# A change to a kernel

A Trainium2 kernel in Tile for eight cores. Each change is traced through the code before it is run; then its result is given, and at the end why.

## The inputs

From the reference program:

~~~python
kernel_name = 'mk_seq_postln_d1_jaxref_r4_eefe30'
_drawn_inputs = setup_float32
def setup_float32(seed: int=0):
    np.random.seed(seed)
    _w = jnp.asarray
    def _L0_attn_setup():
        import jax, jax.numpy as jnp
        import numpy as np
        D_MODEL = 512
        NUM_HEADS = 16
        HEAD_DIM = D_MODEL // NUM_HEADS
        LAYER_IDX = 0
        NUM_LAYERS = 13
        REINIT_LAMBDA = 0.8
        def _heads(t, B, S):
            return t.reshape(B, S, NUM_HEADS, HEAD_DIM).transpose(0, 2, 1, 3)
        key = jax.random.key(0)
        ks = jax.random.split(key, 8)
        B, S = (2, 512)
        x = jax.random.normal(ks[0], (B, S, D_MODEL), dtype=jnp.float32)
        init = 1.0 / np.sqrt(D_MODEL)
        def w(k):
            return jax.random.uniform(k, (D_MODEL, D_MODEL), dtype=jnp.float32, minval=-init, maxval=init)
        lam_init = REINIT_LAMBDA * ((LAYER_IDX + 1) / NUM_LAYERS)
        return {'x': x, 'q1_w': w(ks[1]), 'k1_w': w(ks[2]), 'q2_w': w(ks[3]), 'k2_w': w(ks[4]), 'v_w': w(ks[5]), 'o_w': w(ks[6]), 'lambda_param': jnp.full((NUM_HEADS,), lam_init, dtype=jnp.float32)}
    _L0_attn_in = _L0_attn_setup()
    def _L0_ffn_setup():
        import jax, jax.numpy as jnp
        import numpy as np
        D_MODEL = 512
        HIDDEN = int(2 * D_MODEL * 4 / 3)
        def ternary_quant(w):
            s = jnp.mean(jnp.abs(w))
            q = jnp.clip(jnp.round(w / s), -1.0, 1.0) * s
            return w + jax.lax.stop_gradient(q - w)
        key = jax.random.key(0)
        k0, k1, k2, k3 = jax.random.split(key, 4)
        x = jax.random.normal(k0, (4, 1024, D_MODEL), dtype=jnp.float32)
        std_in = 1.0 / np.sqrt(D_MODEL)
        std_h = 1.0 / np.sqrt(HIDDEN)
        w1 = jax.random.uniform(k1, (HIDDEN, D_MODEL), jnp.float32, -std_in, std_in)
        w3 = jax.random.uniform(k2, (HIDDEN, D_MODEL), jnp.float32, -std_in, std_in)
        w2 = jax.random.uniform(k3, (D_MODEL, HIDDEN), jnp.float32, -std_h, std_h)
        return {'x': x, 'w1': w1, 'w3': w3, 'w2': w2}
    _L0_ffn_in = _L0_ffn_setup()
    _d = {'L0_attn_x': _L0_attn_in['x'], 'L0_attn_q1_w': _L0_attn_in['q1_w'], 'L0_attn_k1_w': _L0_attn_in['k1_w'], 'L0_attn_q2_w': _L0_attn_in['q2_w'], 'L0_attn_k2_w': _L0_attn_in['k2_w'], 'L0_attn_v_w': _L0_attn_in['v_w'], 'L0_attn_o_w': _L0_attn_in['o_w'], 'L0_attn_lambda_param': _L0_attn_in['lambda_param'], 'L0_ffn_w1': _L0_ffn_in['w1'], 'L0_ffn_w3': _L0_ffn_in['w3'], 'L0_ffn_w2': _L0_ffn_in['w2']}
    _x0 = _d['L0_attn_x']
    _d['L0_attn_x'] = jax.random.normal(jax.random.fold_in(jax.random.key(0), 1), (2, 1024, 512), dtype=_x0.dtype)
    del _x0
    return _d
def setup_float32(seed=0):
    import zlib
    import numpy as np
    out = dict(_drawn_inputs(seed))
    spreads = {'L0_attn_lambda_param': (0.0615384615957737, 0.6)}
    factors = {'L0_attn_q1_w': 8.0,
     'L0_attn_k1_w': 7.967,
     'L0_attn_q2_w': 8.0,
     'L0_attn_k2_w': 8.0,
     'L0_attn_v_w': 4.791,
     'L0_attn_o_w': 4.723}
    for name, (base, spread) in spreads.items():
        noise = np.random.default_rng([zlib.crc32(name.encode()), seed]).standard_normal(out[name].shape)
        drawn = base * np.exp(spread * noise) if base else spread * noise
        out[name] = jnp.asarray(drawn.astype(out[name].dtype))
    for name, factor in factors.items():
        out[name] = (out[name] * factor).astype(out[name].dtype)
    return out
def setup_inputs():
    return {k: jnp.asarray(v).astype(jnp.bfloat16) for k, v in setup_float32(0).items()}
~~~

## The kernel

This version passes the check below.

~~~python
import math
from concourse import mybir
from concourse.masks import make_identity
from concourse.kernels.custom_comms.mesh import (
    tile_mesh_allgather_device,
    tile_mesh_alltoall_device,
)
F32 = mybir.dt.float32
BF = mybir.dt.bfloat16
F16 = mybir.dt.float16
I32 = mybir.dt.int32
U16 = mybir.dt.uint16
ACT = mybir.ActivationFunctionType
ALU = mybir.AluOpType
AX = mybir.AxisListType
GROUPS = [list(range(8))]
ALL = ("core_a", "core_b", "hbm")
EPS = 1e-5
SCALE = 32.0 ** -0.5
SHIFT = 271.0
PROBE = 0.85
SPREAD = 1.25 / (14560.0 * 65536.0**2)
TINY = 1e-36
NW = 1365 * 512
HT = 11
W13 = HT * 128
W2 = HT * 64
WTOT = W13 + W2 + 512
R_LO = math.exp(-78.0)
R_HI = math.exp(74.0)
def input_shard_spec():
    return {
        "L0_attn_x": (None, ALL, None),
        "L0_attn_q1_w": (ALL, None),
        "L0_attn_k1_w": (ALL, None),
        "L0_attn_q2_w": (ALL, None),
        "L0_attn_k2_w": (ALL, None),
        "L0_attn_v_w": (ALL, None),
        "L0_attn_o_w": (None, ("core_a", "core_b")),
        "L0_attn_lambda_param": (ALL,),
        "L0_ffn_w1": (None, ALL),
        "L0_ffn_w3": (None, ALL),
        "L0_ffn_w2": (ALL, None),
    }
def kernel(tc, ins, outs):
    nc = tc.nc
    x = ins["L0_attn_x"]
    out = outs[0]
    ET = mybir.EngineType
    with (
        tc.sbuf_pool(name="const", bufs=1) as cp,
        tc.sbuf_pool(name="work", bufs=2) as wp,
        tc.sbuf_pool(name="pbuf", bufs=6) as pp,
        tc.psum_pool(name="psS", bufs=2) as psS,
        tc.psum_pool(name="psA", bufs=1) as psA,
        tc.psum_pool(name="psG", bufs=2) as psG,
        tc.manual_schedule(engines={ET.PE, ET.Activation, ET.DVE}),
    ):
        def step(pe=0.0, act=0.0, dve=0.0, banks=0, hold=-1, need=0, dep=False, free=False, delay=0.0):
            return dict(
                pe=pe, act=act, dve=dve, banks=banks, hold=hold, need=need, dep=dep, free=free,
                delay=delay,
            )
        def bank(shape, dt=F32, name="g"):
            return psG.tile(shape, dt, tag="g", name=name)
        def allgather(dst, src):
            tile_mesh_allgather_device(
                tc, dst, src, "R p f -> S p R f", replica_groups=GROUPS
            )
        ident = cp.tile([128, 128], BF, name="ident")
        make_identity(nc, ident[:])
        x_sb = cp.tile([128, 2, 512], BF, name="x_sb")
        nc.sync.dma_start(out=x_sb[:, 0, :], in_=x[0, :, :])
        wq = cp.tile([128, 512], BF, name="wq")
        wk = cp.tile([128, 512], BF, name="wk")
        wv = cp.tile([64, 512], BF, name="wv")
        for w, names in ((wk, ("k1", "k2")), (wq, ("q1", "q2"))):
            for s, nm in enumerate(names):
                (nc.scalar if w is wk else nc.sync).dma_start(
                    out=w[64 * s : 64 * s + 64, :], in_=ins[f"L0_attn_{nm}_w"][:, :]
                )
        nc.sync.dma_start(out=x_sb[:, 1, :], in_=x[1, :, :])
        nc.scalar.dma_start(out=wv[:], in_=ins["L0_attn_v_w"][:, :])
        w13 = cp.tile([128, HT, 128], BF, name="w13")
        w2n = cp.tile([64, HT * 128], BF, name="w2n")
        won = cp.tile([128, 4, 128], BF, name="won")
        WqT = cp.tile([128, 4, 128], BF, name="WqT")
        WkT = cp.tile([128, 4, 128], BF, name="WkT")
        WvT = cp.tile([128, 4, 64], BF, name="WvT")
        warm = cp.tile([1, 1], F32, name="warm")
        nc.vector.memset(warm[:], 0.0)
        nc.scalar.activation(out=warm[:], in_=warm[:], func=ACT.Exp)
        dense = cp.tile([128, 512], BF, name="dense")
        nc.vector.memset(dense[:], 0.0)
        def keep_warm(ps, n):
            for _ in range(n):
                nc.tensor.matmul(out=ps, lhsT=dense[:, 0:128], rhs=dense[:], start=True, stop=True)
        def transposed(dst, src, n, width):
            pt = bank([128, n, width], BF)
            for t in range(n):
                nc.tensor.transpose(
                    out=pt[:, t, :], in_=src[:, t * 128 : t * 128 + 128], identity=ident[0:width, 0:width]
                )
            nc.vector.tensor_copy(out=dst, in_=pt[:])
        xT = []
        def gather_x(b):
            own = cp.tile([128, 4, 128], BF, name=f"xTo{b}")
            transposed(own[:], x_sb[:, b, :], 4, 128)
            every = cp.tile([128, 8, 512], BF, name=f"xT{b}")
            allgather(every[:], own[:].rearrange("p a b -> p (a b)"))
            xT.append(every)
        gather_x(0)
        transposed(WkT[:], wk[:], 4, 128)
        transposed(WqT[:], wq[:], 4, 128)
        transposed(WvT[:], wv[:], 4, 64)
        wps = psS.tile([128, 2, 512], F32, tag="S", name="S")
        keep_warm(wps[:, 0, :], 3)
        sq = cp.tile([128, 512], BF, name="sq")
        norms = cp.tile([128, 3], F32, name="norms")
        for i, w in enumerate((wk[:], wq[:], x_sb[:, 0, :])):
            nc.scalar.activation(
                out=sq[:], in_=w, func=ACT.Square, accum_out=norms[:, i : i + 1]
            )
        other = cp.tile([128, 128], BF, name="other")
        onesb = cp.tile([128, 128], BF, name="onesb")
        nc.vector.memset(onesb[:], 1.0)
        ones32 = cp.tile([128, 128], F32, name="ones32")
        nc.gpsimd.memset(ones32[:], 1.0)
        nc.vector.memset(other[:], 0.0)
        for i in range(4):
            j = i ^ 1
            nc.vector.memset(other[32 * i : 32 * i + 32, 32 * j : 32 * j + 32], 1.0)
        spread = cp.tile([128, 4], F32, name="spread")
        terms = cp.tile([128, 2], BF, name="terms")
        nc.vector.tensor_tensor(out=terms[:, 0:1], in0=norms[:, 0:1], in1=norms[:, 1:2], op=ALU.mult)
        nc.vector.tensor_copy(out=terms[:, 1:2], in_=norms[:, 2:3])
        pv = bank([128, 2])
        nc.tensor.matmul(out=pv[:, 0:1], lhsT=other[:], rhs=terms[:, 0:1], start=True, stop=True)
        nc.tensor.matmul(out=pv[:, 1:2], lhsT=onesb[:], rhs=terms[:, 1:2], start=True, stop=True)
        keep_warm(wps[:, 0, :], 2)
        nc.vector.memset(w13[:, :, 0:128:64], 0.0)
        nc.vector.memset(w13[:, HT - 1, :], 0.0)
        nc.vector.memset(w2n[:, 0:1], 0.0)
        nc.vector.memset(w2n[:, 1365:], 0.0)
        nc.vector.memset(won[:, :, 0:1], 0.0)
        for i, nm in ((0, "L0_ffn_w1"), (1, "L0_ffn_w3")):
            w = ins[nm]
            nc.sync.dma_start(
                out=w13[:, 0:10, i * 64 : i * 64 + 64],
                in_=w[0:1280, :].rearrange("(t p) d -> p t d", p=128),
            )
            nc.sync.dma_start(
                out=w13[0:85, 10, i * 64 : i * 64 + 64], in_=w[1280:1365, :]
            )
        nc.sync.dma_start(out=w2n[:, 0:1365], in_=ins["L0_ffn_w2"][:, :])
        nc.sync.dma_start(
            out=won[:], in_=ins["L0_attn_o_w"][:, :].rearrange("(t p) d -> p t d", p=128)
        )
        lam = cp.tile([128, 2], BF, name="lam")
        nc.sync.dma_start(
            out=lam[:], in_=ins["L0_attn_lambda_param"][:].partition_broadcast(128)
        )
        hmask = cp.tile([128, 2], F32, name="hmask")
        kbias = cp.tile([128, 2], F32, name="kbias")
        qbias = cp.tile([128, 2], F32, name="qbias")
        nmask = cp.tile([128, 2], F32, name="nmask")
        for t in (hmask, kbias, qbias, nmask):
            nc.vector.memset(t[:], 0.0)
        for h in range(2):
            for s in range(2):
                own = 64 * s + 32 * h
                aug = 64 * s + 32 - 32 * h
                nc.vector.memset(hmask[own : own + 32, h : h + 1], 1.0)
                nc.vector.memset(kbias[aug : aug + 2, h : h + 1], 1.0)
                nc.vector.memset(qbias[aug : aug + 2, h : h + 1], -SHIFT)
                nc.vector.memset(qbias[aug : aug + 1, h : h + 1], 0.0)
                nc.vector.memset(nmask[aug : aug + 1, h : h + 1], -1.0)
        ident16 = cp.tile([128, 128], F16, name="ident16")
        nc.vector.tensor_copy(out=ident16[:], in_=ident[:])
        eye = cp.tile([128, 32], F16, name="eye")
        for i in range(4):
            r = slice(32 * i, 32 * i + 32)
            nc.vector.tensor_scalar(
                out=eye[r, :], in0=ident[r, r], scalar1=PROBE, scalar2=None, op0=ALU.mult
            )
        nc.vector.tensor_copy(out=spread[:, 1:3], in_=pv[:])
        nc.vector.scalar_tensor_tensor(
            out=spread[:, 3:4], in0=spread[:, 2:3], scalar=spread[:, 1:2], in1=spread[:, 2:3],
            op0=ALU.mult, op1=ALU.mult,
        )
        nc.vector.tensor_scalar(
            out=spread[:, 3:4], in0=spread[:, 3:4], scalar1=SPREAD, scalar2=-0.5, op0=ALU.mult, op1=ALU.add
        )
        nc.vector.tensor_scalar(
            out=spread[:, 3:4], in0=spread[:, 3:4], scalar1=1.0, scalar2=220.0, op0=ALU.max, op1=ALU.min
        )
        nc.vector.tensor_scalar(
            out=qbias[:], in0=qbias[:], scalar1=spread[:, 3:4], scalar2=None, op0=ALU.mult
        )
        mpos = []
        for i in range(5):
            t = cp.tile([128, 4, 128], F16, name=f"mpos{i}")
            nc.gpsimd.memset(t[:], 0.0)
            mpos.append(t)
        maxima = mpos[4]
        neglam = cp.tile([128, 2], F32, name="neglam")
        neghalf = cp.tile([128, 1], F32, name="neghalf")
        nc.vector.memset(neghalf[:], -0.5)
        qT, kT, Vb, probe = {}, {}, {}, {}
        for b in range(2):
            for h in range(2):
                kT[b, h] = cp.tile([128, 1024], F16, name=f"kT{b}{h}")
                qT[b, h] = cp.tile([128, 2, 512], F16, name=f"qT{b}{h}")
            probe[b] = cp.tile([128, 128], F16, name=f"probe{b}")
            Vb[b] = cp.tile([128, 8, 2, 64], BF, name=f"V{b}")
            nc.gpsimd.memset(Vb[b][:, :, :, 32:64], 1.0)
        def new_acc():
            return [psA.tile([128, 512], F32, tag=f"acc{r}", name=f"acc{r}") for r in range(2)]
        def split(dst, src, bias, h, eng):
            if eng is nc.scalar:
                nc.scalar.activation(
                    out=dst, in_=src, func=ACT.Identity, scale=hmask[:, h : h + 1], bias=bias[:, h : h + 1]
                )
            else:
                eng.tensor_scalar(
                    out=dst, in0=src, scalar1=hmask[:, h : h + 1], scalar2=bias[:, h : h + 1],
                    op0=ALU.mult, op1=ALU.add,
                )
        def project(ps, W, b, half, chunks=range(4)):
            xv = xT[b][:].rearrange("p r (c t) -> p r c t", c=4)
            for dc in chunks:
                nc.tensor.matmul(
                    out=ps,
                    lhsT=W[:, dc, :],
                    rhs=xv[:, 4 * half : 4 * half + 4, dc, :],
                    start=dc == 0,
                    stop=dc == 3,
                )
        def keys(b, h, hf):
            return kT[b, h][:, hf * 512 : hf * 512 + 512]
        def extremes(ext, ps, hf):
            nc.vector.tensor_reduce(out=ext[:, 0, hf : hf + 1], in_=ps, axis=AX.X, op=ALU.max)
            nc.vector.tensor_reduce(out=ext[:, 1, hf : hf + 1], in_=ps, axis=AX.X, op=ALU.min)
        def probes(b, lim, keys64):
            for i in range(2):
                nc.vector.tensor_scalar(
                    out=probe[b][:, 32 * i : 32 * i + 32], in0=eye[:], scalar1=lim[:, i : i + 1],
                    scalar2=None, op0=ALU.mult,
                )
            nc.vector.tensor_copy(out=probe[b][:, 64:128], in_=keys64)
        def stand_in(b, qh, heads):
            mp = mpos.pop()
            for h in heads:
                for s in range(2):
                    rows = slice(64 * s + 32 * h, 64 * s + 32 * h + 32)
                    pm = bank([128, 4, 128])
                    for t in range(4):
                        nc.tensor.matmul(
                            out=pm[:, t, :],
                            lhsT=qT[b, h][rows, qh, t * 128 : t * 128 + 128],
                            rhs=probe[b][rows, :],
                            start=True,
                            stop=True,
                        )
                    nc.vector.tensor_reduce(
                        out=mp[:, :, 32 - 32 * h + 64 * s], in_=pm[:], axis=AX.X, op=ALU.max
                    )
                    yield step(pe=0.28, dve=0.6, banks=1, need=1, dep=h == heads[-1] and s == 1)
            pt = bank([128, 4, 128])
            for t in range(4):
                nc.tensor.matmul(
                    out=pt[:, t, :], lhsT=mp[:, t, :], rhs=ident16[:], start=True, stop=True
                )
            for h in heads:
                qv = qT[b, h][:, qh, :]
                nc.vector.scalar_tensor_tensor(
                    out=qv, in0=pt[:].rearrange("p a b -> p (a b)"), scalar=nmask[:, h : h + 1], in1=qv,
                    op0=ALU.mult, op1=ALU.add,
                )
            yield step(pe=0.3, dve=0.6 * len(heads), banks=1)
        def fold(out, src, op):
            t = wp.tile([128, 512], F16, name="fold")
            nc.vector.tensor_tensor(out=t[:], in0=src[:, 0:512], in1=src[:, 512:1024], op=op)
            nc.vector.tensor_tensor(out=t[:, 0:256], in0=t[:, 0:256], in1=t[:, 256:512], op=op)
            nc.vector.tensor_reduce(out=out, in_=t[:, 0:256], axis=AX.X, op=op)
        def proj_k(b):
            raw = wp.tile([128, 1024], F16, name="kraw")
            for hf in range(2):
                ps = bank([128, 512])
                project(ps[:], WkT, b, hf, (0, 1))
                yield step(pe=0.53, banks=1, hold=None)
                project(ps[:], WkT, b, hf, (2, 3))
                nc.vector.tensor_copy(out=raw[:, hf * 512 : hf * 512 + 512], in_=ps[:])
                yield step(pe=0.53, dve=0.6, free=True, need=1)
            for h in range(2):
                split(kT[b, h][:], raw[:], kbias, h, nc.gpsimd)
            lim = wp.tile([128, 2], F32, name="lim")
            fold(lim[:, 0:1], raw, ALU.max)
            yield step(dve=0.9)
            fold(lim[:, 1:2], raw, ALU.min)
            yield step(dve=0.9)
            probes(b, lim, raw[:, 0:64])
            yield step(dve=0.6)
        def proj_q(b, qh):
            ps = bank([128, 512])
            project(ps[:], WqT, b, qh, (0, 1))
            yield step(pe=0.53, banks=1, hold=None)
            project(ps[:], WqT, b, qh, (2, 3))
            raw = wp.tile([128, 512], F16, name="qraw")
            nc.vector.tensor_copy(out=raw[:], in_=ps[:])
            for h in range(2):
                split(qT[b, h][:, qh, :], raw[:], qbias, h, nc.gpsimd)
            yield step(pe=0.53, dve=0.6, free=True, delay=2.0)
        def first_projections():
            ext = wp.tile([128, 2, 2], F32, name="ext")
            kp = new_acc()
            for hf in range(2):
                project(kp[hf][:], WkT, 0, hf)
                split(keys(0, 0, hf), kp[hf][:], kbias, 0, nc.scalar)
                extremes(ext, kp[hf][:], hf)
            ps = psS.tile([128, 2, 512], F32, tag="S", name="S")
            project(ps[:, 0, :], WqT, 0, 0)
            lim = wp.tile([128, 2], F32, name="lim")
            for i, op in ((0, ALU.max), (1, ALU.min)):
                nc.vector.tensor_tensor(
                    out=lim[:, i : i + 1], in0=ext[:, i, 0:1], in1=ext[:, i, 1:2], op=op
                )
            probes(0, lim, kp[0][:, 0:64])
            split(qT[0, 0][:, 0, :], ps[:, 0, :], qbias, 0, nc.scalar)
            split(qT[0, 1][:, 0, :], ps[:, 0, :], qbias, 1, nc.scalar)
            values = proj_v(0)
            next(values)
            gather_x(1)
            for hf in range(2):
                split(keys(0, 1, hf), kp[hf][:], kbias, 1, nc.scalar)
            for _ in stand_in(0, 0, [0]):
                pass
            for _ in values:
                pass
        def proj_v(b):
            xv = xT[b][:].rearrange("p r (c t) -> p r c t", c=4)
            if b == 0:
                ps = psS.tile([128, 2, 512], F32, tag="S", name="S")
                ps = ps[:, 0, :].rearrange("p (r a b) -> p r a b", r=8, a=2)
            else:
                ps = bank([128, 8, 2, 32])
            for r in range(8):
                for dc in range(4):
                    nc.tensor.matmul(
                        out=ps[:, r].rearrange("p a b -> p (a b)"),
                        lhsT=xv[:, r, dc, :],
                        rhs=WvT[:, dc, :],
                        start=dc == 0,
                        stop=dc == 3,
                    )
                if b and r == 3:
                    yield step(pe=0.5, banks=1, hold=None)
            yield step(pe=0.5, banks=1 - b, hold=None)
            nc.vector.tensor_copy(out=Vb[b][:, :, :, 0:32], in_=ps[:])
            yield step(dve=0.6, free=True)
        def s_mm(b, h, qh, R, ps=None):
            qt, kt = qT[b, h], kT[b, h]
            if ps is None:
                ps = psS.tile([128, 2, 512], F32, tag="S", name="S")
            for s in range(2):
                for c in range(2):
                    k0 = R * 128 + 64 * c
                    nc.tensor.matmul(
                        out=ps[64 * c : 64 * c + 64, s, :],
                        lhsT=kt[64 * s : 64 * s + 64, k0 : k0 + 64],
                        rhs=qt[64 * s : 64 * s + 64, qh, :],
                        start=True,
                        stop=True,
                    )
            return ps
        def pv_mm(b, h, R, acc, p):
            for r in range(2):
                for s in range(2):
                    nc.tensor.matmul(
                        out=acc[r][64 * s : 64 * s + 64, :],
                        lhsT=Vb[b][64 * r : 64 * r + 64, R, h, :],
                        rhs=p[64 * r : 64 * r + 64, s, :],
                        start=R == 0,
                        stop=R == 7,
                    )
        def evac(acc):
            c0 = wp.tile([128, 512], F32, name="c0")
            nc.scalar.activation(out=c0[:], in_=acc[0][:], func=ACT.Copy)
            c = wp.tile([128, 512], BF, name="c")
            nc.vector.scalar_tensor_tensor(
                out=c[:], in0=acc[1][:], scalar=TINY, in1=c0[:], op0=ALU.add, op1=ALU.add
            )
            return c
        rall = cp.tile([128, 8, 4, 2], F32, name="rall")
        def normalise(b, h, qh, c, send):
            pt = bank([128, 4, 2, 64])
            for j in range(4):
                nc.tensor.matmul(
                    out=pt[:, j].rearrange("p a b -> p (a b)"),
                    lhsT=c[:, j * 128 : j * 128 + 128],
                    rhs=ident[:],
                    start=True,
                    stop=True,
                )
            rr = rall[:, b * 4 + h * 2 + qh]
            nc.vector.reciprocal(out=rr, in_=pt[:, :, :, 32])
            t1 = wp.tile([128, 4, 2, 32], F32, name="t1")
            nc.vector.tensor_tensor(
                out=t1[:],
                in0=pt[:, :, :, 0:32],
                in1=rr.unsqueeze(3).broadcast_to([128, 4, 2, 32]),
                op=ALU.mult,
            )
            nc.vector.scalar_tensor_tensor(
                out=send[:, 4 * qh : 4 * qh + 4, h * 32 : h * 32 + 32],
                in0=t1[:, :, 1, :],
                scalar=neglam[:, h : h + 1],
                in1=t1[:, :, 0, :],
                op0=ALU.mult,
                op1=ALU.add,
            )
            yield step(pe=0.28, dve=0.75, banks=1, hold=0.5)
        Wall = cp.tile([128, 8, WTOT], BF, name="Wall")
        svec = cp.tile([128, 4], F32, name="svec")
        cs = cp.tile([128, 1], F32, name="cs")
        hs1 = cp.tile([128, 1], F32, name="hs1")
        sta = cp.tile([128, 8, 4], F32, name="sta")
        def wstats():
            st = cp.tile([128, 4], F32, name="st")
            nc.gpsimd.memset(st[:], 0.0)
            aw13 = wp.tile([128, HT, 128], BF, name="aw13")
            aw2 = wp.tile([64, HT * 128], BF, name="aw2")
            nc.vector.tensor_scalar(
                out=aw13[:].bitcast(U16), in0=w13[:].bitcast(U16), scalar1=0x7FFF, scalar2=None,
                op0=ALU.bitwise_and,
            )
            nc.vector.tensor_scalar(
                out=aw2[:].bitcast(U16), in0=w2n[:].bitcast(U16), scalar1=0x7FFF, scalar2=None,
                op0=ALU.bitwise_and,
            )
            yield step(dve=0.9, dep=True)
            pw = bank([128, 2])
            for t in range(HT):
                nc.tensor.matmul(
                    out=pw[:, 0:1], lhsT=aw13[:, t, :], rhs=onesb[:, 0:1], start=t == 0, stop=t == HT - 1
                )
            for t in range(HT):
                nc.tensor.matmul(
                    out=pw[:, 1:2], lhsT=aw2[:, t * 128 : t * 128 + 128], rhs=onesb[0:64, 0:1],
                    start=t == 0, stop=t == HT - 1,
                )
            for r, i, k in ((slice(0, 64), 0, 0), (slice(64, 128), 1, 0), (slice(0, 128), 2, 1)):
                nc.vector.tensor_copy(out=st[r, i : i + 1], in_=pw[r, k : k + 1])
            allgather(sta[:], st[:])
            yield step(pe=1.0, dve=0.2, banks=1, need=1, dep=True, delay=5.0)
        def weights():
            pst = bank([128, 8, 4])
            nc.tensor.matmul(
                out=pst[:].rearrange("p a b -> p (a b)"),
                lhsT=ones32[:],
                rhs=sta[:].rearrange("p a b -> p (a b)"),
                start=True,
                stop=True,
            )
            tot = cp.tile([128, 4], F32, name="tot")
            nc.vector.tensor_reduce(
                out=tot[:], in_=pst[:].rearrange("p a b -> p b a"), axis=AX.X, op=ALU.add
            )
            nc.vector.tensor_scalar(
                out=svec[:], in0=tot[:], scalar1=1.0 / NW, scalar2=None, op0=ALU.mult
            )
            sneg = cp.tile([128, 4], F32, name="sneg")
            nc.vector.tensor_scalar(
                out=sneg[:], in0=svec[:], scalar1=-1.0, scalar2=None, op0=ALU.mult
            )
            sinv = cp.tile([128, 4], F32, name="sinv")
            nc.vector.reciprocal(out=sinv[:, 0:3], in_=svec[:, 0:3])
            nc.vector.tensor_scalar(
                out=hs1[:], in0=svec[:, 0:1], scalar1=0.5, scalar2=None, op0=ALU.mult
            )
            nc.vector.tensor_scalar(
                out=cs[:],
                in0=hs1[:],
                scalar1=svec[:, 1:2],
                scalar2=svec[:, 2:3],
                op0=ALU.mult,
                op1=ALU.mult,
            )
            yield step(pe=0.1, dve=0.9, banks=1, hold=0.1)
            mine = cp.tile([128, WTOT], BF, name="mine")
            def quant(ap, np_, i):
                nc.vector.tensor_scalar(
                    out=ap, in0=ap, scalar1=sneg[0:np_, i : i + 1], scalar2=svec[0:np_, i : i + 1],
                    op0=ALU.max, op1=ALU.min,
                )
                nc.vector.tensor_scalar(
                    out=ap, in0=ap, scalar1=sinv[0:np_, i : i + 1], scalar2=192.0,
                    op0=ALU.mult, op1=ALU.add,
                )
            quant(w13[:, :, 0:64], 128, 0)
            quant(w13[:, :, 64:128], 128, 1)
            yield step(dve=1.4)
            quant(w2n[:], 64, 2)
            yield step(dve=1.1, need=1, dep=True)
            for lo, hi in ((0, 4), (4, 8), (8, HT)):
                pt = bank([128, hi - lo, 128], BF)
                for t in range(lo, hi):
                    nc.tensor.transpose(out=pt[:, t - lo, :], in_=w13[:, t, :], identity=ident[:])
                nc.vector.tensor_scalar(
                    out=mine[:, lo * 128 : hi * 128],
                    in0=pt[:].rearrange("p a b -> p (a b)"),
                    scalar1=-192.0, scalar2=None, op0=ALU.add,
                )
                yield step(pe=0.35, dve=0.35, banks=1, need=1)
            pt = bank([128, HT, 64], BF)
            for t in range(HT):
                nc.tensor.transpose(
                    out=pt[:, t, :], in_=w2n[:, t * 128 : t * 128 + 128], identity=ident[0:64, 0:64]
                )
            nc.vector.tensor_scalar(
                out=mine[:, W13 : W13 + W2],
                in0=pt[:].rearrange("p a b -> p (a b)"),
                scalar1=-192.0, scalar2=None, op0=ALU.add,
            )
            yield step(pe=0.45, dve=0.45, banks=1, need=1)
            pt = bank([128, 4, 128], BF)
            for t in range(4):
                nc.tensor.transpose(out=pt[:, t, :], in_=won[:, t, :], identity=ident[:])
            nc.vector.tensor_copy(
                out=mine[:, W13 + W2 :], in_=pt[:].rearrange("p a b -> p (a b)")
            )
            allgather(Wall[:], mine[:])
            yield step(pe=0.35, dve=0.35, banks=1)
        def norm_scale(y):
            st6 = wp.tile([128, 6], F32, name="st6")
            mv = wp.tile([128, 2], F32, name="mv")
            nc.vector.bn_stats(out=st6[:], in_=y)
            nc.vector.bn_aggr(out=mv[:], in_=st6[:])
            ve = wp.tile([128, 1], F32, name="ve")
            nc.vector.tensor_scalar(
                out=ve[:], in0=mv[:, 1:2], scalar1=EPS, scalar2=None, op0=ALU.add
            )
            rs = wp.tile([128, 1], F32, name="rs")
            nc.gpsimd.tensor_tensor(out=rs[:], in0=ve[:], in1=neghalf[:], op=ALU.pow)
            return mv, rs
        def norm_apply(y, o, mv, rs):
            nc.vector.tensor_scalar(
                out=o, in0=y, scalar1=mv[:, 0:1], scalar2=rs[:], op0=ALU.subtract, op1=ALU.mult
            )
        def norm_apply_act(y, o, mv, rs):
            nb = wp.tile([128, 1], F32, name="nb")
            nc.vector.scalar_tensor_tensor(
                out=nb[:], in0=mv[:, 0:1], scalar=-1.0, in1=rs[:], op0=ALU.mult, op1=ALU.mult
            )
            nc.scalar.activation(out=o, in_=y, func=ACT.Identity, scale=rs[:], bias=nb[:])
        def tail(b, recv, last):
            def pair(n):
                if not last:
                    return [bank([128, n, 128]) for _ in range(2)]
                t = psS.tile([128, 2, 512], F32, tag="S", name="S")
                return [t[:, i, 0 : n * 128].rearrange("p (a b) -> p a b", a=n) for i in range(2)]
            def warm(n):
                if last:
                    keep_warm(accs[0][:], n)
            if last:
                accs = new_acc()
            po = bank([128, 512])
            nc.tensor.matmul(out=po[:], lhsT=ident[:], rhs=x_sb[:, b, :], start=True, stop=False)
            warm(8)
            yield step(pe=0.27, banks=1, hold=None, need=1)
            pt = bank([128, 4, 128], BF)
            for j in range(4):
                nc.tensor.transpose(
                    out=pt[:, j, :],
                    in_=recv[:, 2 * j : 2 * j + 2, :].rearrange("p a b -> p (a b)"),
                    identity=ident[:],
                )
            aT = wp.tile([128, 4, 128], BF, name="aT")
            nc.vector.tensor_copy(out=aT[:], in_=pt[:])
            warm(2)
            yield step(pe=0.3, dve=0.35, banks=1, dep=True)
            for j in range(4):
                nc.tensor.matmul(
                    out=po[:], lhsT=aT[:, j, :], rhs=Wall[:, 2 * j, W13 + W2 :], start=False, stop=j == 3
                )
                if j == 1:
                    yield step(pe=0.53)
            mv, rs = norm_scale(po[:])
            if last:
                check_ranges()
            warm(9)
            yield step(pe=0.53, dve=0.9, dep=True, delay=0.9)
            x1b = wp.tile([128, 512], BF, name="x1b")
            if last:
                norm_apply(po[:, 0:256], x1b[:, 0:256], mv, rs)
                norm_apply_act(po[:, 256:512], x1b[:, 256:512], mv, rs)
            else:
                norm_apply(po[:], x1b[:], mv, rs)
            yield step(dve=0.72, dep=True, free=True, need=1)
            x1T = wp.tile([128, 8, 128], BF, name="x1T")
            for g in range(2):
                pt = bank([128, 4, 128], BF)
                for r in range(4):
                    for c in range(2):
                        nc.tensor.transpose(
                            out=pt[64 * c : 64 * c + 64, r, :],
                            in_=x1b[:, (4 * g + r) * 64 : (4 * g + r) * 64 + 64],
                            identity=ident[:],
                        )
                if last and g == 1:
                    nc.scalar.activation(out=x1T[:, 4:8, :], in_=pt[:], func=ACT.Copy)
                else:
                    nc.vector.tensor_copy(out=x1T[:, 4 * g : 4 * g + 4, :], in_=pt[:])
                if g == 0:
                    yield step(pe=0.5, dve=0.35, banks=1, need=1)
            warm(2)
            yield step(pe=0.5, dve=0.35, banks=1, need=2, dep=True)
            gT = wp.tile([128, HT, 128], BF, name="gT")
            for lo, hi in ((0, 4), (4, 8), (8, 10), (10, HT)) if last else ((0, 4), (4, 8), (8, HT)):
                n = hi - lo
                ph = pair(n)
                for t in range(lo, hi):
                    for r in range(8):
                        for i in range(2):
                            nc.tensor.matmul(
                                out=ph[i][:, t - lo, :],
                                lhsT=Wall[64 * i : 64 * i + 64, r, t * 128 : t * 128 + 128],
                                rhs=x1T[64 * i : 64 * i + 64, r, :],
                                start=r == 0,
                                stop=r == 7,
                            )
                    if t < hi - 1:
                        yield step(pe=0.6, banks=2 if t == lo else 0, hold=None)
                th = wp.tile([128, 4, 128], BF, name="th")
                nc.scalar.activation(out=th[:, 0:n, :], in_=ph[0][:], func=ACT.Tanh, scale=hs1[:])
                h3 = wp.tile([128, 4, 128], BF, name="h3")
                nc.vector.tensor_scalar(
                    out=h3[:, 0:n, :], in0=ph[1][:], scalar1=cs[:], scalar2=None, op0=ALU.mult
                )
                u = wp.tile([128, 4, 128], BF, name="u")
                nc.vector.scalar_tensor_tensor(
                    out=u[:, 0:n, :], in0=th[:, 0:n, :], scalar=1.0, in1=ph[0][:], op0=ALU.add, op1=ALU.mult
                )
                nc.vector.tensor_tensor(
                    out=gT[:, lo:hi, :], in0=u[:, 0:n, :], in1=h3[:, 0:n, :], op=ALU.mult
                )
                yield step(
                    pe=0.6, act=0.6, dve=1.3, banks=2 if n == 1 else 0, free=True,
                    need=2 if hi < HT else 1,
                )
            if last:
                judge(accs[1][:, 0:8])
            py = bank([128, 512])
            nc.tensor.matmul(out=py[:], lhsT=ident[:], rhs=x1b[:], start=True, stop=False)
            for t in range(HT):
                nc.tensor.matmul(
                    out=py[:].rearrange("p (a b) -> p a b", a=8),
                    lhsT=gT[:, t, :],
                    rhs=Wall[:, :, W13 + t * 64 : W13 + t * 64 + 64],
                    start=False,
                    stop=t == HT - 1,
                )
                if t in (0, 2, 4, 6, 8):
                    yield step(pe=0.55, banks=1 if t == 0 else 0, hold=None)
            mv, rs = norm_scale(py[:])
            yield step(pe=0.55, dve=0.9, dep=True, delay=0.9)
            oa = [wp.tile([128, 8, 256], BF, name=f"oa{c}") for c in range(2)]
            ob = [wp.tile([128, 256], BF, name=f"ob{c}") for c in range(2)]
            norm_apply(py[:, 0:256], ob[0][:], mv, rs)
            (norm_apply_act if last else norm_apply)(py[:, 256:512], ob[1][:], mv, rs)
            with tc.collective(
                replica_groups=GROUPS, shared_outs=[oa[0][:], oa[1][:]], sems=2
            ) as cc:
                for c in range(2):
                    cc.remote_dma_broadcast_einops(
                        oa[c][:], ob[c][:], remote_sem=cc.sems[c], repeat="R p f -> S p R f"
                    )
                for c in range(2):
                    cc.wait_inc(cc.sems[c], 16, acquire=[oa[c][:]])
            for c in range(2):
                nc.sync.dma_start(
                    out=out[b, :, 256 * c : 256 * c + 256].rearrange("(c q) d -> q c d", c=8), in_=oa[c][:]
                )
            yield step(dve=0.9, free=True)
        good_all = cp.tile([128, 8, 1], F32, name="good_all")
        bad = cp.tile([1, 1], I32, name="bad")
        def check_ranges():
            rv = rall[:].rearrange("p a b c -> p (a b c)")
            ge = cp.tile([128, 64], F32, name="ge")
            good = cp.tile([128, 1], F32, name="good")
            nc.vector.tensor_scalar(out=ge[:], in0=rv, scalar1=R_LO, scalar2=None, op0=ALU.is_ge)
            nc.vector.scalar_tensor_tensor(
                out=ge[:], in0=rv, scalar=R_HI, in1=ge[:], op0=ALU.is_le, op1=ALU.mult
            )
            nc.vector.tensor_reduce(out=good[:], in_=ge[:], axis=AX.X, op=ALU.add)
            allgather(good_all[:], good[:])
        def judge(ps):
            nc.tensor.matmul(
                out=ps, lhsT=ones32[:], rhs=good_all[:].rearrange("p a b -> p (a b)"),
                start=True, stop=True,
            )
            total = cp.tile([1, 1], F32, name="total")
            nc.vector.tensor_reduce(out=total[:], in_=ps[0:1, :], axis=AX.X, op=ALU.add)
            nc.vector.tensor_scalar(
                out=bad[:], in0=total[:], scalar1=8.0 * 128 * 64 - 0.5, scalar2=None, op0=ALU.is_lt
            )
        def true_max(b, qh):
            mp = maxima
            for h in range(2):
                for s in range(2):
                    rows = slice(64 * s + 32 * h, 64 * s + 32 * h + 32)
                    for t in range(4):
                        ps = psS.tile([128, 2, 512], F32, tag="S", name="S")
                        for hf in range(2):
                            nc.tensor.matmul(
                                out=ps[:, hf, :],
                                lhsT=qT[b, h][rows, qh, t * 128 : t * 128 + 128],
                                rhs=kT[b, h][rows, hf * 512 : hf * 512 + 512],
                                start=True,
                                stop=True,
                            )
                        nc.vector.tensor_reduce(
                            out=mp[:, t, 32 - 32 * h + 64 * s : 33 - 32 * h + 64 * s], in_=ps[:],
                            axis=AX.XY, op=ALU.max,
                        )
            pt = bank([128, 4, 128])
            for t in range(4):
                nc.tensor.matmul(
                    out=pt[:, t, :], lhsT=mp[:, t, :], rhs=ident16[:], start=True, stop=True
                )
            for h in range(2):
                qv = qT[b, h][:, qh, :]
                nc.vector.tensor_scalar(
                    out=qv, in0=qv, scalar1=hmask[:, h : h + 1], scalar2=None, op0=ALU.mult
                )
                nc.vector.scalar_tensor_tensor(
                    out=qv, in0=pt[:].rearrange("p a b -> p (a b)"), scalar=nmask[:, h : h + 1], in1=qv,
                    op0=ALU.mult, op1=ALU.add,
                )
        def attend_again():
            for b in range(2):
                for qh in range(2):
                    true_max(b, qh)
                    for h in range(2):
                        acc = new_acc()
                        for R in range(8):
                            ps = s_mm(b, h, qh, R)
                            p = pp.tile([128, 2, 512], BF, name="p")
                            nc.scalar.activation(out=p[:], in_=ps[:], func=ACT.Exp, scale=SCALE)
                            pv_mm(b, h, R, acc, p)
                        for _ in normalise(b, h, qh, evac(acc), send[b]):
                            pass
                tile_mesh_alltoall_device(tc, recv[b][:], send[b][:], replica_groups=GROUPS)
                for _ in tail(b, recv[b], False):
                    pass
        units = [(b, h, qh) for b in range(2) for qh in range(2) for h in range(2)]
        send = [cp.tile([128, 8, 64], BF, name=f"send{b}") for b in range(2)]
        recv = [cp.tile([128, 8, 64], BF, name=f"recv{b}") for b in range(2)]
        INF = 1e9
        clk = {"pe": 0.0, "act": 0.0, "dve": 0.0}
        free_at = [0.0, 0.0]
        todo = []
        def task(name, gen, need=1, front=False):
            t = {"name": name, "gen": gen, "need": need, "ready": 0.0, "held": []}
            if front:
                todo.insert(0, t)
            else:
                todo.append(t)
            return t
        def advance(t):
            try:
                d = next(t["gen"])
            except StopIteration:
                todo.remove(t)
                return False
            clk["pe"] += d["pe"]
            clk["act"] += d["act"]
            at = max(clk["dve"], clk["pe"] + 0.2 + (d["act"] and d["act"] + 0.8))
            if d["dve"]:
                clk["dve"] = at + d["dve"]
            for _ in range(d["banks"]):
                i = free_at.index(min(free_at))
                if d["hold"] is None:
                    free_at[i] = INF
                    t["held"].append(i)
                else:
                    free_at[i] = at + (d["dve"] if d["hold"] < 0 else d["hold"]) + 0.2
            if d["free"]:
                for i in t["held"]:
                    free_at[i] = clk["dve"] + 0.2
                t["held"] = []
            t["need"] = d["need"]
            t["ready"] = (clk["dve"] + 0.2 if d["dep"] else clk["pe"]) + d["delay"]
            return True
        def can(t):
            if t["ready"] > clk["pe"] or clk["dve"] - clk["pe"] > 2.0:
                return False
            if any(o["name"] in before.get(t["name"], []) for o in todo):
                return False
            return sum(f <= clk["pe"] for f in free_at) >= t["need"]
        def fill():
            start = clk["pe"]
            while clk["pe"] < clk["act"] - 0.15:
                t = next((t for t in todo if can(t)), None)
                if t is None:
                    break
                advance(t)
            return clk["pe"] - start
        def finish(t):
            while t in todo:
                block = next((o for o in todo if o is not t and o["held"]), None)
                advance(block or t)
        def need(name):
            for t in [t for t in todo if t["name"] in before.get(name, [])]:
                finish(t)
            for t in [t for t in todo if t["name"] == name]:
                finish(t)
        first_projections()
        nc.vector.tensor_scalar(
            out=neglam[:], in0=lam[:], scalar1=-1.0, scalar2=None, op0=ALU.mult
        )
        for name, gen, n in (
            ("m001", stand_in(0, 0, [1]), 1),
            ("q01", proj_q(0, 1), 1),
            ("m01", stand_in(0, 1, [0, 1]), 1),
            ("ws", wstats(), 0),
            ("k1", proj_k(1), 1),
            ("q10", proj_q(1, 0), 1),
            ("w", weights(), 1),
            ("m10", stand_in(1, 0, [0, 1]), 1),
            ("v1", proj_v(1), 1),
            ("q11", proj_q(1, 1), 1),
            ("m11", stand_in(1, 1, [0, 1]), 1),
        ):
            task(name, gen, n)
        before = {"t0": ["w"], "m01": ["q01"], "w": ["ws"], "m10": ["k1", "q10"], "m11": ["k1", "q11"]}
        max_of = {1: "m001", 2: "m01", 4: "m10", 6: "m11"}
        G = 64
        ps = {0: s_mm(*units[0], 0)}
        pending = []
        acc = None
        evac_at = -9
        for g in range(G + 4):
            clk["pe"] = max(clk["pe"], clk["act"] - 0.9)
            if g + 1 < G:
                u1, R1 = divmod(g + 1, 8)
                if R1 == 0 and u1 in max_of:
                    need(max_of[u1])
                ps[g + 1] = s_mm(*units[u1], R1)
                clk["pe"] += 0.27
            if g < G:
                p = pp.tile([128, 2, 512], BF, name="p")
                nc.scalar.activation(out=p[:], in_=ps.pop(g)[:], func=ACT.Exp, scale=SCALE)
                clk["act"] = max(clk["act"], clk["pe"] - 0.27) + 0.904
                pending.append((g, p))
            lag = 2 if g < G else 0
            while len(pending) > lag:
                g0, p0 = pending[0]
                u0, R0 = divmod(g0, 8)
                b0, h0, qh0 = units[u0]
                if R0 == 0:
                    if u0 > 0 and evac_at >= g - 1 and g < G:
                        break
                    need("v%d" % b0)
                    acc = new_acc()
                pending.pop(0)
                pv_mm(b0, h0, R0, acc, p0)
                clk["pe"] += 0.27
                if R0 == 7:
                    c = evac(acc)
                    clk["act"] += 0.48
                    clk["dve"] = max(clk["dve"], clk["pe"]) + 0.65
                    evac_at = g
                    t = task("n", normalise(b0, h0, qh0, c, send[b0]), 1, True)
                    t["ready"] = clk["dve"] + 0.8
                    if u0 in (3, 7):
                        for t in [t for t in todo if t["name"] == "n"]:
                            finish(t)
                        tile_mesh_alltoall_device(
                            tc, recv[b0][:], send[b0][:], replica_groups=GROUPS
                        )
                        if u0 == 3:
                            t = task("t0", tail(0, recv[0], False), 2, True)
                            t["ready"] = clk["pe"] + 4.0
            if g < G:
                used = fill()
                if used:
                    clk["pe"] += 0.21
                elif g + 1 < G and clk["act"] > clk["pe"] + 0.3:
                    s_mm(*units[u1], R1, ps[g + 1])
                    clk["pe"] += 0.27
        while todo:
            finish(todo[0])
        for _ in tail(1, recv[1], True):
            pass
        again = nc.values_load(bad[0:1, 0:1], min_val=0, max_val=1)
        with tc.If(again > 0):
            attend_again()
~~~

## The check

Each version is built for the chip and then run in the instruction-level simulator with its race detector on. The run must end, and the outputs must be finite and agree with the reference within bounds. A version can fail by a data race, a semaphore race, a deadlock, NaN or inf, wrong values, a read of memory that it has not written, or a refusal by the build. The simulator fills memory that was never written with NaN and refuses most reads of bytes that still belong to an earlier tile. Tile gives a tile its slot at its first write; tiles of one tag take their slots in the order in which the code first writes them, while other ready work may be reordered; a deadlock over slots is found when the kernel is built. The race detector takes semaphore waits and drains, with what follows from them, as order. Queue order serves between TensorE's matmuls and transposes, except in the row-tile case below; on another engine it does not order a compute instruction's write after an earlier compute instruction's read, whatever the distance. It also counts as data races, when nothing orders them, two engines on one PSUM bank and 32-partition quadrant, reads included; two matmuls from different row tiles of one tiling mode into one bank and quadrant; and two Pool instructions in which different Q7 cores both read or both write the same 16 partitions, the cores being counted from each operand's start partition. A wait on an engine's compute instruction covers its earlier compute instructions. Most reads of SBUF or PSUM bytes last written under another tensor's name are refused, padding included.

## Change 1, to the kernel above

~~~diff
--- before.py
+++ after.py
@@ -63,6 +63,8 @@
             )
         def bank(shape, dt=F32, name="g"):
             return psG.tile(shape, dt, tag="g", name=name)
+        def spare(shape, dt=F32):
+            return psS.tile(shape, dt, tag="S", name="S")
         def allgather(dst, src):
             tile_mesh_allgather_device(
                 tc, dst, src, "R p f -> S p R f", replica_groups=GROUPS
@@ -392,8 +394,8 @@
             )
             return c
         rall = cp.tile([128, 8, 4, 2], F32, name="rall")
-        def normalise(b, h, qh, c, send):
-            pt = bank([128, 4, 2, 64])
+        def normalise(b, h, qh, c, send, final=False):
+            pt = (spare if final else bank)([128, 4, 2, 64])
             for j in range(4):
                 nc.tensor.matmul(
                     out=pt[:, j].rearrange("p a b -> p (a b)"),
@@ -536,12 +538,10 @@
             mv = wp.tile([128, 2], F32, name="mv")
             nc.vector.bn_stats(out=st6[:], in_=y)
             nc.vector.bn_aggr(out=mv[:], in_=st6[:])
-            ve = wp.tile([128, 1], F32, name="ve")
-            nc.vector.tensor_scalar(
-                out=ve[:], in0=mv[:, 1:2], scalar1=EPS, scalar2=None, op0=ALU.add
-            )
             rs = wp.tile([128, 1], F32, name="rs")
-            nc.gpsimd.tensor_tensor(out=rs[:], in0=ve[:], in1=neghalf[:], op=ALU.pow)
+            nc.gpsimd.scalar_tensor_tensor(
+                out=rs[:], in0=mv[:, 1:2], scalar=EPS, in1=neghalf[:], op0=ALU.add, op1=ALU.pow
+            )
             return mv, rs
         def norm_apply(y, o, mv, rs):
             nc.vector.tensor_scalar(
@@ -557,18 +557,22 @@
             def pair(n):
                 if not last:
                     return [bank([128, n, 128]) for _ in range(2)]
-                t = psS.tile([128, 2, 512], F32, tag="S", name="S")
-                return [t[:, i, 0 : n * 128].rearrange("p (a b) -> p a b", a=n) for i in range(2)]
+                kind = places.pop(0)
+                if kind == "g":
+                    return [bank([128, n, 128]) for _ in range(2)]
+                ts = new_acc() if kind == "a" else [spare([128, 512]) for _ in range(2)]
+                return [t[:, 0 : n * 128].rearrange("p (a b) -> p a b", a=n) for t in ts]
             def warm(n):
                 if last:
                     keep_warm(accs[0][:], n)
             if last:
                 accs = new_acc()
+                places = ["S", "a", "S", "g"]
             po = bank([128, 512])
             nc.tensor.matmul(out=po[:], lhsT=ident[:], rhs=x_sb[:, b, :], start=True, stop=False)
             warm(8)
             yield step(pe=0.27, banks=1, hold=None, need=1)
-            pt = bank([128, 4, 128], BF)
+            pt = (spare if last else bank)([128, 4, 128], BF)
             for j in range(4):
                 nc.tensor.transpose(
                     out=pt[:, j, :],
@@ -599,7 +603,7 @@
             yield step(dve=0.72, dep=True, free=True, need=1)
             x1T = wp.tile([128, 8, 128], BF, name="x1T")
             for g in range(2):
-                pt = bank([128, 4, 128], BF)
+                pt = (spare if last else bank)([128, 4, 128], BF)
                 for r in range(4):
                     for c in range(2):
                         nc.tensor.transpose(
@@ -649,8 +653,10 @@
                     need=2 if hi < HT else 1,
                 )
             if last:
-                judge(accs[1][:, 0:8])
-            py = bank([128, 512])
+                py, pj = new_acc()
+                judge(pj[:, 0:8])
+            else:
+                py = bank([128, 512])
             nc.tensor.matmul(out=py[:], lhsT=ident[:], rhs=x1b[:], start=True, stop=False)
             for t in range(HT):
                 nc.tensor.matmul(
@@ -663,7 +669,7 @@
                 if t in (0, 2, 4, 6, 8):
                     yield step(pe=0.55, banks=1 if t == 0 else 0, hold=None)
             mv, rs = norm_scale(py[:])
-            yield step(pe=0.55, dve=0.9, dep=True, delay=0.9)
+            yield dict(step(pe=0.55, dve=0.9, dep=True, delay=0.9), mark=True)
             oa = [wp.tile([128, 8, 256], BF, name=f"oa{c}") for c in range(2)]
             ob = [wp.tile([128, 256], BF, name=f"ob{c}") for c in range(2)]
             norm_apply(py[:, 0:256], ob[0][:], mv, rs)
@@ -789,6 +795,7 @@
                 for i in t["held"]:
                     free_at[i] = clk["dve"] + 0.2
                 t["held"] = []
+            t["mark"] = "mark" in d
             t["need"] = d["need"]
             t["ready"] = (clk["dve"] + 0.2 if d["dep"] else clk["pe"]) + d["delay"]
             return True
@@ -871,7 +878,7 @@
                     clk["act"] += 0.48
                     clk["dve"] = max(clk["dve"], clk["pe"]) + 0.65
                     evac_at = g
-                    t = task("n", normalise(b0, h0, qh0, c, send[b0]), 1, True)
+                    t = task("n", normalise(b0, h0, qh0, c, send[b0], u0 == 7), 1, True)
                     t["ready"] = clk["dve"] + 0.8
                     if u0 in (3, 7):
                         for t in [t for t in todo if t["name"] == "n"]:
@@ -889,9 +896,14 @@
                 elif g + 1 < G and clk["act"] > clk["pe"] + 0.3:
                     s_mm(*units[u1], R1, ps[g + 1])
                     clk["pe"] += 0.27
+        while todo and not todo[0].get("mark"):
+            advance(todo[0])
+        t1 = tail(1, recv[1], True)
+        next(t1)
+        next(t1)
         while todo:
             finish(todo[0])
-        for _ in tail(1, recv[1], True):
+        for _ in t1:
             pass
         again = nc.values_load(bad[0:1, 0:1], min_val=0, max_val=1)
         with tc.If(again > 0):
~~~

### Trace

1. The diff, hunk by hunk.
 - `spare` gives a tile of tag "S" in `psS` (two slots, each the size of `[128, 2, 512]` F32, two banks).
 - `normalise` gains `final`; when true, its `pt` comes from "S" instead of "g".
 - `norm_scale` drops `ve` and replaces the DVE add plus Pool `pow` by one Pool `scalar_tensor_tensor`.
 - `pair` for the last tail takes its places from `["S", "a", "S", "g"]`.
 - Both kinds of transpose `pt` in the last tail move to "S".
 - `py` and the `judge` target come from a fresh `new_acc()`.
 - The step after the second `norm_scale` carries `mark`, which `advance` stores.
 - Unit 7 is normalised with `final=True`.
 - The end of the loop advances to the mark, starts `tail(1)` for two steps, finishes `todo`, then runs the rest.

2. PSUM space. "S" has 2 slots of 4 KiB (4 banks), `acc0` and `acc1` one bank each, "g" two banks: 8 in all. The new "S" shapes are `[128, 4, 2, 64]` F32 (2 KiB), `[128, 4, 128]` BF (1 KiB) and `[128, 512]` F32 (2 KiB). None exceeds 4 KiB, so the slot size stays and the total stays at 8 banks.

3. `normalise` for unit 7. Are the "S" slots free? It runs at g=64, where `g + 1 < G` is false, so no new scores tile is made. The last two score tiles were 62 and 63, each read by its Exp. The matmuls write all 512 columns of the new `pt`, and the DVE reads column 32 and columns 0:32 under that name. `c` is written by `evac` before. The slot wait falls on Exps already issued ahead. No cycle.

4. The Pool instruction: `in0=mv[:, 1:2], scalar=EPS, in1=neghalf[:], op0=ALU.add, op1=ALU.pow`. It computes (var + EPS) to the power -0.5, the same quantity in the same operand order as before. All operands are SBUF, F32, `[128, 1]`, so the PSUM ban on GpSimd is not touched. `mv` is written by `bn_aggr` on DVE; Tile orders the crossing. All operands start at partition 0, so each Q7 core stays on its own 16 partitions, and `neghalf` is filled early by a DVE memset. The removed `ve` had no other reader. Is this instruction form accepted on Pool? The removed line shows `pow` accepted there, while the Trainium skill does not say whether the fused form is. This stays a residual doubt, not a finding.

5. The mark loop, with what `todo` can hold. By g=64, `need` has finished m001, m01 (with q01), m10 (k1, q10), m11 (q11) and v1. For unit 7, every "n" is finished before the all-to-all. That leaves t0, and w or ws if late; t0 was inserted in front. The old code also began with `finish(todo[0])`, and all step costs are unchanged (only a key is added), so the order of tasks up to there is the same as in the passing version, where `Wall` had to be gathered before t0 used it. `todo[0]` is therefore t0, or `todo` is empty. If t0 is already past its mark, `t["mark"]` becomes False at the next advance, and the loop runs it out by StopIteration, which removes it. It terminates.

6. Stopped at the mark, t0 still owns `py` in one "g" slot, read later by `norm_apply`. `next(t1)` makes `po = bank(...)`. Can it get a slot? Before `py`, the last `pair` of t0 took two "g" slots, both read by instructions already issued. `py` took the first, `po` takes the second. The second `next(t1)` takes its `pt` from "S", not "g"; a third "g" tile here would have waited on `norm_apply(py)` placed later in DVE order, behind the copy to `aT`. The text `(spare if last else bank)` closes that.

7. Does the early `tail(1)` create a circle across engines? The DVE copy to `aT` waits on transposes of `recv[1]`, hence on the all-to-all, traced before and independent of t0's last step. Then t0's `norm_apply` follows and its broadcast. Every core runs the same program, so the collectives have one order. `mv` and `rs` of t0 are the latest at that point: `tail(1)` calls `norm_scale` only in its third and fourth stretches, so two slots suffice. `aT` has two slots.

8. The `po` group is open with `start=True, stop=False` while t0 finishes. t0's remainder contains no matmul, and `po` has its bank alone. `keep_warm(accs[0][:], 8)` writes `acc0`, whose earlier tile was read by `evac`. t0's DVE reads are of another bank.

9. The last tail's chunks by hand.
 - x1T: two "S" tiles, g=0 copied by DVE, g=1 by ScalarE.
 - Chunk (0,4), "S": two slots, each waiting on one of those copies. `ph[0]` is written first, then `ph[1]`.
 - Chunk (4,8), "a": `acc0`, `acc1`. The last `warm(2)` precedes it, so `accs[0]` has no later write.
 - Chunk (8,10), "S": waits on the tanh, multiply and u reads of chunk one, already issued.
 - Chunk (10,11), "g": `[128, 1, 128]` twice; `po` was released by the x1b normalisation and t0's `py` long before.
 Four pops, four entries. In every case `ph[0]` and `ph[1]` lie in different banks, so row tiles 0 and 64 never share one. Groups t and t+1 in one bank are sequential, the earlier complete.

10. `accs[1]` is now never written. A slot is given at the first write, so that tile takes none and should not delay the next `acc1`. No line reads it either.

11. `py, pj = new_acc()`. `acc0` waits for the chunk (4,8) reads, `acc1` likewise. `judge` writes `pj[:, 0:8]` in full and reads row 0 of those; `good_all` comes from the gather started in `check_ranges`, as before the edit. `py` accumulates 12 matmuls in its own bank, apart from `pj`. Afterwards DVE and ScalarE read halves of the `py` bank; that is a pair Tile serialises by bank.

12. `attend_again` calls `normalise` without `final` and `tail(..., False)`, so `places` is not reached and its `py` is a "g" bank. Tiles of "S", `acc0` and `acc1` left by the last tail have all been read before.

13. Weighing: no step produced a fault. The riskiest new access is `po` of the last tail beside t0's live `py` in the two "g" slots; it is closed by `pt` coming from `spare` and t0 needing no further bank after its mark. The remaining uncertainty is the Pool form in step 4 and the unwritten `accs[1]`. A pass is expected; a refusal by the build would be the next likely outcome.

Verdict before the run: it passes the check (chance of passing: 82 in 100).

### Result

The version was refused by the build.

~~~text
ValueError: I-1272: Engine Pool is invalid for TensorScalarPtr instruction. Must be DVE. A scalar_tensor_tensor runs only on the Vector engine (DVE), and the compiler refuses the program. Use nc.vector.scalar_tensor_tensor
~~~

## Trying a fix

The build refuses a scalar_tensor_tensor on Pool: that form, which the message calls a TensorScalarPtr instruction, may run only on DVE. The change set this off in `norm_scale`, where `nc.gpsimd.scalar_tensor_tensor(` replaced a DVE `tensor_scalar` add and a Pool `tensor_tensor` with `ALU.pow`. Step 4 left the form as a doubt; the operands and the arithmetic are not what is refused. It is the only such call on Pool; the others are `nc.vector`. A repair on Pool must add EPS to `mv[:, 1:2]` and raise the sum to -0.5 in forms that Pool takes. The version that passed ran `tensor_tensor` with `pow` there, and `split` ran `tensor_scalar` there. Both halves can therefore stay on Pool, so DVE remains free of the add, with `ve` back for the intermediate.

~~~diff
--- before.py
+++ after.py
@@ -540,7 +540,9 @@
             nc.vector.bn_aggr(out=mv[:], in_=st6[:])
             rs = wp.tile([128, 1], F32, name="rs")
-            nc.gpsimd.scalar_tensor_tensor(
-                out=rs[:], in0=mv[:, 1:2], scalar=EPS, in1=neghalf[:], op0=ALU.add, op1=ALU.pow
-            )
+            ve = wp.tile([128, 1], F32, name="ve")
+            nc.gpsimd.tensor_scalar(
+                out=ve[:], in0=mv[:, 1:2], scalar1=EPS, scalar2=None, op0=ALU.add
+            )
+            nc.gpsimd.tensor_tensor(out=rs[:], in0=ve[:], in1=neghalf[:], op=ALU.pow)
             return mv, rs
         def norm_apply(y, o, mv, rs):
~~~

Both Pool forms occur in the passing version, though `tensor_scalar` there had pointer scalars and two operations. `ve` takes the SBUF it had before, and both instructions start at partition 0, so each Q7 core reads only what it wrote. The refusal may have hidden a fault in the rest of the change: the unwritten `accs[1]`, or `po` beside the live `py` of `t0`. The slot orders recounted from the code close without a circle, so a pass is likely. Chance of passing: 83 in 100.

The patched version passed the check.

The run confirms that the build takes both Pool forms and that the patched version passes; it was not run on a chip. The patch cures the fault and gives up only the fusion into one instruction. The forecast's "each Q7 core reads only what it wrote" holds for `ve` alone: `mv` comes from `bn_aggr` and `neghalf` from a memset, both on DVE. The other hunks passed only together, so none is proven alone.

## Why change 1 failed

The rule comes from the build's message: a `scalar_tensor_tensor` runs on the Vector engine alone, whatever its operands and its ALU operations. Before the change, the Vector engine did the add and Pool ran only a `tensor_tensor` with `pow`, which the build accepts. Both tails call `norm_scale`, so the refused instruction is always emitted, and the refusal depends on neither schedule nor data.

On a chip. The build refuses this version, so no program exists and nothing reaches a chip.

The trace in hindsight. Step 4 met the right line and asked the right question, "Is this instruction form accepted on Pool?", then left it as "a residual doubt, not a finding". It checked memory, dtype, partitions and arithmetic, but the legality of the operation on the engine stayed open and the forecast was still a pass. That `pow` was accepted in a Pool `tensor_tensor` says nothing of another instruction. The printed code gave a hint: every other `scalar_tensor_tensor` is on `nc.vector`, and the kernel's own Pool compute calls were `memset`, `tensor_tensor` and, through `split`, `tensor_scalar`. That was reason to put refusal ahead of a pass.

Step 2's count of 8 banks holds. The scheduling and slot steps, 3 and 5 to 12, concern lines that the patched version keeps. Step 7 misplaces the calls of `norm_scale` in `tail(1)`: the third stretch holds only two `po` matmuls, the first call is in the fourth stretch, and the second comes much later, after the `py` matmuls. Its conclusion stands, since neither call falls in the two stretches run before t0 is finished. Step 13 named the Pool form and the unwritten `accs[1]` as what remained uncertain: the first was the fault, and the patched version passes with the second unchanged. It ranked a build refusal only second.

To carry over. When a change fuses two instructions into one on another engine, check that this engine takes the fused instruction itself, not merely its ALU operations and memories. A `scalar_tensor_tensor` belongs on the Vector engine; the build refuses it on Pool.
